# A change to a kernel

A Trainium2 kernel in raw Bass. Each change is traced through the code before it is run; then its result is given, and at the end why.

## The inputs

From the reference program:

~~~python
kernel_name = 'mk_gnn_resnorm_d1_gnn_r8_697fc6'
~~~

The reference program's inputs, by name, type and shape:

~~~text
x: float32 [6250, 256]
src: int32 [100000]
dst: int32 [100000]
L0_gnn_Wq: float32 [256, 256]
L0_gnn_bq: float32 [256]
L0_gnn_Wk: float32 [256, 256]
L0_gnn_bk: float32 [256]
L0_gnn_Wv: float32 [256, 256]
L0_gnn_bv: float32 [256]
L0_gnn_Wp: float32 [256, 256]
L0_gnn_bp: float32 [256]
L0_gnn_ln_g: float32 [256]
L0_gnn_ln_b: float32 [256]
L0_gnn_W1: float32 [1024, 256]
L0_gnn_b1: float32 [1024]
L0_gnn_W2: float32 [256, 1024]
L0_gnn_b2: float32 [256]
~~~

## The kernel

This version passes the check below. Parts that the changes do not touch are left out, as marked.

~~~python
import concourse.bass as bass
from concourse import mybir
from contextlib import ExitStack
P = 128
C, H = 256, 8
HD = C // H
HIDDEN = 4 * C
KC = C // P
FC = HIDDEN // P
ACC = C + H
KVW = 2 * C + H
TILES = 4
SLOTS = 8
HALF_TURN = SLOTS // 2
# ... lines 15 to 17 left out
PAIR_TILES = 2 * TILES
# ... lines 19 to 25 left out
ROOT_SHARE = float(C) ** -0.5
ROOT_STEPS = 3 + 3 + 5 + 1
NORM_STEPS = 2 + ROOT_STEPS
ROOT_MAGIC = float(0x5F3759DF)
NO_NODE = 1 << 20
SB = 2 * P
# ... lines 32 to 35 left out
CHECK_STEPS = 13
NODE_WEIGHTS_FROM = 16
BIAS_SPLIT = (14, 16, 18)
X_TILE = TILES - 1
# ... lines 40 to 52 stand in the diff
    PAIRS = BATCHES // 2
    TURNS = -(-(BATCHES + 3) // SLOTS)
    LOOPED = max(TURNS - 7, 0) // 2
    LOOP_FROM = 6 if LOOPED else TURNS - 1
    X_TURN = 2 if LOOPED else TURNS
    X_EARLY = X_FIRST + X_ODD
# ... lines 59 to 64 stand in the diff
    Q_UNITS = EARLY_Q + TURNS - 1
    Q_CHECKED = (PAIRS - 2) // 4
    ROWS = UNITS * SB
    KV_HALVES = sum(kv_halves(u) for u in range(UNITS))
    SUPERBLOCKS = -(-nodes // SB)
    FIRST_ROWS = nodes - (SUPERBLOCKS - 1) * SB
# ... lines 71 to 73 left out
def kv_halves(u):
    return 1 if u * SB + P >= NODES else 2
def x_turn(turn):
    return not isinstance(turn, int) or X_TURN <= turn < LOOP_FROM + 2 * LOOPED
def x_early(turn, i):
    p = 4 * turn + i // 2 if isinstance(turn, int) else X_ODD
    return X_FIRST + p if p < X_ODD else None
def x_tiles(turn, i):
    if not isinstance(turn, int):
        return (X_TILE,) if i == X_SLOT else ()
    return tuple(t for u, b, t in X_TILES if (u, b) == (turn, i))
def x_index(turn, i):
# ... lines 86 to 96 stand in the diff
    f32, f32r, i32 = mybir.dt.float32, mybir.dt.float32r, mybir.dt.int32
    ALU, ACT, AX = mybir.AluOpType, mybir.ActivationFunctionType, mybir.AxisListType
    kv_dram = nc.dram_tensor("kv_rows", [KV_HALVES * P, 2 * C], f32).ap()
    q_dram = nc.dram_tensor("q_rows", [Q_UNITS * SB, 2 * C], f32r).ap()
    q_rows_dram = q_dram.bitcast(f32)
    agg_dram = nc.dram_tensor("agg_rows", [ROWS, ACC], f32).ap()
    ctx, early = ExitStack(), ExitStack()
    with ctx:
        def sb(name, shape, dt=f32, stack=ctx):
            return stack.enter_context(nc.sbuf_tensor(name, shape, dt))
        def sem(name):
            return ctx.enter_context(nc.semaphore(name))
# ... lines 109 to 117 left out
        xq_sb = sb("xq_sb", [P, KC, SB])
# ... lines 119 to 125 left out
        b1_sb = sb("b1_sb", [P, FC])
        general_flag = sb("general_flag", [1, 1], i32)
        bases_sb = sb("bases_sb", [P, PAIRS + 1], i32)
        dloc = sb("dloc", [P, EDGE_COLS])
# ... lines 130 to 138 stand in the diff
        onehotT = sb("onehotT", [P, 4, 2 * P], f32r)
        onehot = sb("onehot", [P, 4, PAIR_TILES, WIN])
        qwin = sb("qwin", [P, 4, 2, C], f32r)
        acc_sb = sb("acc_sb", [P, 2, ACC])
# ... lines 143 to 155 left out
        hT = sb("hT", [P, KC, SB])
        hid = sb("hid", [P, FC, SB])
# ... lines 158 to 165 left out
        g_dst_sb = sb("g_dst_sb", [P, HALF], i32)
        g_dloc = sb("g_dloc", [P, HALF])
        bias_in = sb("bias_in", [1, 5 * C], f32, early)
        bias_lo = sb("bias_lo", [1, 5 * C], f32r, early)
        dst_sb = sb("dst_sb", [P, EDGE_COLS], i32, early)
        beyond = sb("beyond", [P, EDGE_COLS], f32, early)
        parts = sb("parts", [P, 3, PAIR_TILES + 1], f32, early)
        tile_start = sb("tile_start", [P, 2, TILES], f32, early)
        wkv_sb = sb("wkv_sb", [P, 2, KC, 2 * C], f32r, early)
        bkv_sb = sb("bkv_sb", [P, 2 * C], f32, early)
        xT_sb = sb("xT_sb", [P, X_SLOTS, KC, SB], f32, early)
        xT_parts = sb("xT_parts", [P, 2, 2, KC, SB], f32r, early)
        kv_out = sb("kv_out", [P, ST_SLOTS, 2, 2 * C], f32, early)
        early.close()
        kv = sb("kv", [P, SLOTS, TILES, KVW])
        prod = sb("prod", [P, 2, TILES * C])
        staged = sb("staged", [P, 2, ACC])
        clipped = sb("clipped", [P, 2, TILES * H])
        score = sb("score", [P, 2, TILES * H])
# ... lines 185 to 188 left out
        bank7 = ctx.enter_context(nc.psum_tensor("bank7", [P, 512], f32))
# ... lines 190 to 207 left out
        s_mm = sem("kv_projected")
# ... lines 209 to 226 left out
        s_kv = [sem(f"kv_in{t}") for t in range(SLOTS)]
        s_xsrc = sem("x_sources_in")
        s_xe = sem("early_x_rows_in")
        s_xg = sem("x_rows_in")
        s_xrow = sem("x_tile_copied")
        s_xkv = sem("x_kv_ready")
        s_xgT = sem("x_rows_transposed")
        s_xgTc = sem("x_columns_copied")
        s_xkvm = sem("x_rows_projected")
# ... lines 236 to 243 left out
        s_part = sem("tiles_summed")
# ... lines 245 to 308 left out
        def x_rows(k):
            if k >= X_EARLY:
                return xg[:, k - X_EARLY]
            return hid[:, k] if k < FC else z[:, k - FC]
        def exists(n, count):
            return 0 <= n < count if isinstance(n, int) else True
        def turns(eng, body):
            for turn in range(LOOP_FROM):
                body(turn, turn // 2, turn % 2)
            if LOOPED:
                with eng.Fori(LOOP_FROM // 2, LOOP_FROM // 2 + LOOPED) as r:
                    body(2 * r, r, 0)
                    body(2 * r + 1, r, 1)
            for turn in range(LOOP_FROM + 2 * LOOPED, TURNS):
                body(turn, turn // 2, turn % 2)
        def gathered(n):
            if not isinstance(n, int) or n < SLOTS:
                return TILES
            return sum((n // 2 * PAIR_TILES + 2 * t + n % 2) * P < EDGES for t in range(TILES))
        def moments_done(turn):
            return turn + max(turn - 2, 0) if isinstance(turn, int) else 2 * turn - 2
        def pairs_needed(s):
            return min(4 * s + 3, PAIRS) if isinstance(s, int) else 4 * s + 3
# ... lines 332 to 351 left out
        def gather_rows(rows, index):
            return nc.gpsimd.indirect_dma_start(
                out=rows, out_offset=None, in_=kv_dram,
                in_offset=bass.IndirectOffsetOnAxis(ap=index, axis=0))
# ... lines 356 to 363 left out
        def wv_transposes(bank=bank6):
# ... lines 365 to 369 left out
        def copy_wvT(bank=bank6):
            return nc.scalar.activation(wvT[:], bank[:], ACT.Copy)
# ... lines 372 to 401 left out
        def h_transposes():
            for k in range(KC):
                for a in range(2):
                    last = nc.tensor.transpose(bank7[:, k * SB + a * P:k * SB + (a + 1) * P],
                                               hn[:, a, k * P:(k + 1) * P], ident[:])
            return last
        def scale_hT():
            for k in range(KC):
                last = nc.scalar.activation(hT[:, k], bank7[:, k * SB:(k + 1) * SB], ACT.Identity,
                                            scale=lngb_sb[:, k, 0:1], bias=lngb_sb[:, k, 1:2])
            return last
        def ffn1_pair(pair, bank=bank7):
            for j in range(2):
                f = 2 * pair + j
                for k in range(KC):
                    last = nc.tensor.matmul(bank[:, j * SB:(j + 1) * SB],
# ... lines 418 to 420 left out
        def bias_pair(pair, bank=bank7):
            for j in range(2):
                f = 2 * pair + j
                last = nc.scalar.activation(hid[:, f], bank[:, j * SB:(j + 1) * SB], ACT.Identity,
# ... lines 425 to 428 left out
        def ffn2_part(fs, bank=bank6):
# ... lines 430 to 437 left out
        def output_sum(bank=bank6):
# ... lines 439 to 444 left out
        def inverse_roots(tiles, step):
            y, v, half, r, t, shift = (root[:, tiles, c:c + 1] for c in range(6))
            step(nc.vector.tensor_scalar(v, mv[:, tiles, 1:2], EPS, None, ALU.add))
            step(nc.vector.tensor_scalar(half, v, -0.5, None, ALU.mult),
                 nc.vector.tensor_scalar(t.bitcast(i32), v.bitcast(i32), 1, None, ALU.logical_shift_right))
            step(nc.vector.tensor_scalar(y.bitcast(i32), t.bitcast(i32), -1.0, ROOT_MAGIC, ALU.mult, ALU.add))
# ... lines 451 to 469 left out
        def node_rows(s, dram, rows):
            if isinstance(s, int) and s == 0:
                return dram[0:FIRST_ROWS, :], rows[0:FIRST_ROWS, 0]
            return dram[bass.ds((s - 1) * SB + FIRST_ROWS, SB), :].rearrange("(a p) n -> p a n", p=P), rows[:]
# ... lines 474 to 484 left out
        def _(sp):
# ... lines 486 to 489 left out
            def load_unit(u):
# ... lines 491 to 493 left out
                sp.dma_start(xT_sb[:, u % X_SLOTS], xT[:, u * SB:(u + 1) * SB].rearrange("(k p) n -> p k n", p=P))\
# ... lines 495 to 508 left out
            def load_destination_rows(turn, t):
                cols = bass.ds(turn * (SLOTS * P) + t * (HALF_TURN * P), HALF_TURN * P)
# ... lines 511 to 520 left out
            sp.dma_start(x_src_sb[:], x_src).then_inc(s_xsrc, 16)
# ... lines 522 to 524 left out
            for u in range(UNITS):
                halves = kv_halves(u)
                sp.wait_ge(s_kvb, 2 * u + halves)
                sp.dma_start(kv_dram[u * SB:u * SB + halves * P, :].rearrange("(a p) n -> p a n", p=P),
# ... lines 529 to 542 left out
            def store_early_q(e):
                sp.wait_ge(s_qb, 2 * e + 2)
                sp.dma_start(q_rows_dram[e * SB:(e + 1) * SB, :].rearrange("(a p) n -> p a n", p=P),
                             unit_parts(early_q[e]))\
                    .then_inc(s_qst, 16)
            def first_q_windows():
                sp.wait_ge(s_qb, 2)
                for i in range(TILES):
# ... lines 551 to 553 left out
            def pair_base(p):
                sp.sem_inc(s_gate_sp, 1)
                return sp.value_load(bases_sb[0:1, bass.ds(p, 1)], min_val=0, max_val=NODES - 1)
            def load_q_windows(p, slot):
                if exists(p - 4, PAIRS):
                    sp.wait_ge(s_qe, 2 * p - 6)
                base = pair_base(p)
                for i in range(TILES):
                    sp.dma_start(row_parts(qwin[WIN * i:WIN * (i + 1), slot]),
                                 q_rows_dram[bass.ds(base + WINDOW_STARTS[i], WIN), :])\
                        .then_inc(s_qwin[slot], 16)
            def load_next_rows(turn, t):
# ... lines 566 to 574 stand in the diff
                    .then_inc(s_src[buffer], 16)
            def load_q_unit(turn):
                if exists(turn - 1, Q_UNITS - EARLY_Q):
                    sp.wait_ge(f_qm, 2 * turn - 1)
                    sp.sem_inc(s_gate_sp, 1)
                sp.dma_start(xq_sb[:], xT[:, bass.ds((turn + EARLY_Q) * SB, SB)].rearrange("(k p) n -> p k n", p=P))\
                    .then_inc(f_xq, 16)
            def store_q_unit(turn):
                sp.wait_ge(f_qb, 2 * turn + 2)
                sp.sem_inc(s_gate_sp, 1)
                sp.dma_start(q_rows_dram[bass.ds((turn + EARLY_Q) * SB, SB), :].rearrange("(a p) n -> p a n", p=P),
                             unit_parts(q_next[:]))\
                    .then_inc(f_qst, 16)
            def store_sums(p, slot):
                base = pair_base(p)
# ... lines 590 to 594 left out
                sp.dma_start(agg_dram[bass.ds(base, STORE_ROWS), :], acc_sb[FIRST_OUT:FIRST_OUT + STORE_ROWS, slot % 2])\
# ... lines 596 to 620 left out
            def edges(turn, r, parity):
                for i in range(SLOTS):
                    n = SLOTS * turn + i
                    done = 4 * turn + i // 2 - 2
                    if i == 0 and exists(turn - 1, Q_UNITS - EARLY_Q):
                        sp.wait_ge(f_qst, 16 * turn)
                    elif i == 0 and isinstance(turn, int) and turn > 0:
                        sp.wait_ge(f_qst, 16 * (Q_UNITS - EARLY_Q))
                    if i % 2 == 1 and exists(done, PAIRS):
                        store_sums(done, (i // 2 + 2) % 4)
                    if i % 2 == 0 and exists(4 * turn + i // 2 + 2, PAIRS):
                        load_q_windows(4 * turn + i // 2 + 2, (i // 2 + 2) % 4)
# ... lines 633 to 639 stand in the diff
                        load_q_unit(turn + 1)
                    if i == 1 and exists(turn - 4, SUPERBLOCKS):
                        store_nodes(turn - 4)
                    if i == 2 and exists(turn - 1, SUPERBLOCKS):
# ... lines 644 to 646 left out
                    if i == 5 and isinstance(turn, int) and turn == TURNS - 1:
# ... lines 648 to 660 left out
            for s in range(max(TURNS - 4, 0), SUPERBLOCKS - 1):
                store_nodes(s)
            for a in range(2):
                sp.wait_ge(f_out, SUPERBLOCKS + a)
                first = (last - 1) * SB + FIRST_ROWS + a * P
                sp.dma_start(out[first:first + P, :], y_out[:, a]).then_inc(f_st, 16)
            sp.wait_ge(f_st, 16 * (SUPERBLOCKS + 1))
            def general():
                sp.sem_inc(g_turn, 1)
                def window(w):
                    sp.wait_ge(g_turn, w * (HALVES * HALF) + 1)
                    sp.sem_inc(s_gate_sp, 1)
                    sp.dma_start(row_parts(qwin[:, 0]), q_rows_dram[bass.ds(w * P, P), :]).then_inc(g_q, 16)
                def group(n, g):
                    sp.wait_ge(g_turn, n * HALF + 1)
                    sp.sem_inc(s_gate_sp, 1)
                    sp.dma_start(src_sb[:, 0], edge_src[:, bass.ds(g * HALF, HALF)]).then_inc(g_src, 16)
                    sp.dma_start(g_dst_sb[:], edge_dst[:, bass.ds(g * HALF, HALF)]).then_inc(g_dst, 16)
                def store(w):
                    sp.wait_ge(g_turn, (w + 1) * (HALVES * HALF) + 1)
                    sp.sem_inc(s_gate_sp, 1)
                    sp.dma_start(agg_dram[bass.ds(w * P, P), :], acc_sb[:, 0]).then_inc(g_st, 16)
# ... lines 683 to 698 left out
        def _(pool):
# ... lines 700 to 702 left out
            nc.gpsimd.iota(iota_row[:], [[1, P]], base=0, channel_multiplier=0,
                           allow_small_or_imprecise_dtypes=True).then_inc(s_const, 1)
            nc.gpsimd.iota(iota_col[:], [[0, 1]], base=0, channel_multiplier=1,
                           allow_small_or_imprecise_dtypes=True).then_inc(s_const, 1)
            nc.gpsimd.memset(one_col[:], 1.0).then_inc(s_const, 1)
            nc.gpsimd.iota(node_ends[:], [[SB, CHECKED]], base=FIRST_ROWS, channel_multiplier=0,
                           allow_small_or_imprecise_dtypes=True).then_inc(s_const, 1)
            nc.gpsimd.iota(q_ends[:], [[SB, Q_CHECKED]], base=EARLY_Q * SB - STORE_ROWS, channel_multiplier=0,
                           allow_small_or_imprecise_dtypes=True).then_inc(s_const, 1)
            pool.wait_ge(s_const, 7)
            for i in range(TILES):
                if i:
                    pool.wait_ge(s_placer, i)
                nc.gpsimd.iota(place_row[WIN * i:WIN * (i + 1), :], [[0, 1]], base=WINDOW_STARTS[i],
                               channel_multiplier=1, allow_small_or_imprecise_dtypes=True).then_inc(s_placer, 1)
            nc.gpsimd.memset(one_rows[:].bitcast(f32), 1.0).then_inc(s_const, 1)
            pool.wait_ge(s_ident, 1)
            pool.wait_ge(s_placer, TILES)
# ... lines 721 to 728 stand in the diff
                    .then_inc(s_xe if k < X_EARLY else s_xg, 16)
            pool.wait_ge(s_chk, 8)
            pool.wait_ge(s_lo, 16)
            for t in range(min(ST_SLOTS, UNITS)):
                pool.wait_ge(s_kvst[t], 16 * (-(-(UNITS - t) // ST_SLOTS)))
            def edges(turn, r, parity):
                for i in range(SLOTS):
                    n = SLOTS * turn + i
                    buffer = 2 * parity + i // 4
                    if not exists(n, BATCHES):
# ... lines 739 to 745 stand in the diff
                            pool.sem_inc(s_gate_pool, 1)
                        if t == 2 and exists(n - SUM_LAG, BATCHES):
                            pool.wait_ge(s_part, n - SUM_LAG + 1)
                            pool.sem_inc(s_gate_pool, 1)
                        gather_rows(kv[:, i, t, 0:2 * C], src_sb[:, buffer, col:col + 1]).then_inc(s_kv[i], 16)
            turns(pool, edges)
            def general():
                def group(n, g):
                    pool.wait_ge(g_src, 16 * (n + 1))
                def tile(m, n, i):
                    pool.wait_ge(g_turn, m + 1)
                    pool.sem_inc(s_gate_pool, 1)
                    gather_rows(kv[:, 0, 0, 0:2 * C], src_sb[:, 0, i:i + 1]).then_inc(g_kv[i], 16)
# ... lines 759 to 761 left out
        def _(pe):
# ... lines 763 to 781 left out
            for u in range(UNITS):
                if u:
                    pe.wait_ge(s_xlo, u + 1)
                for a in range(kv_halves(u)):
# ... lines 786 to 788 left out
                    if n == 0:
                        first_rows(quad[:, 0, :]).then_inc(s_mm, 1)
# ... lines 791 to 794 left out
                    ) for k in range(KC)]).then_inc(s_mm, 1)
            def project_early_q(e):
                n = KV_HALVES + e
# ... lines 798 to 805 left out
            def subtract_early_q(e):
                pe.wait_ge(s_qb, 2 * e + 1)
                subtract_rounded(quad[:, (KV_HALVES + e) % 4], early_q[e]).then_inc(s_qm, 1)
# ... lines 809 to 813 left out
            def q_rows(n, slot, p, uses):
# ... lines 815 to 819 left out
                for part in range(2):
                    for i in range(TILES):
# ... lines 822 to 825 left out
            def sums(n, slot, p):
# ... lines 827 to 829 left out
                for i in range(TILES):
                    last = nc.tensor.matmul(bank4[WIN * i:WIN * (i + 1), 0:ACC],
                                            onehot[:, slot // 2, TILES * (slot % 2) + i, :], kv[:, slot, i, C:KVW],
                                            start=(slot % 2 == 0 and (i > 0 or not exists(p - 1, PAIRS))),
                                            stop=(slot % 2 == 1), skip_group_check=(i == 0))
                last.then_inc(s_part, 1)
# ... lines 836 to 845 left out
            def transpose_x(k, rows, bank=bank7, col=0):
                for j in range(KC):
                    last = nc.tensor.transpose(bank[:, col + j * P:col + (j + 1) * P], rows[:, j * P:(j + 1) * P], ident[:])
                last.then_inc(s_xgT, 1)
            def project_x(k, columns, bank=bank7):
                pe.wait_ge(s_xgTc, k + 1)
                bias_matmul(bank[:], BKV)
                for j in range(KC):
# ... lines 854 to 859 stand in the diff
                pe.wait_ge(s_lo, 16)
                pe.wait_ge(s_xq, EARLY_Q)
                project_early_q(0)
                pe.wait_ge(s_xe, 16 * X_EARLY)
                transpose_x(0, x_rows(0), bank7, 0)
                transpose_x(1, x_rows(1), bank7, SB)
# ... lines 866 to 870 left out
                project_x(0, hT[:, :, 0:P])
                subtract_early_q(1)
                pe.wait_ge(s_xgTc, X_FIRST)
                project_x(1, hT[:, :, P:SB], bank4)
                pe.wait_ge(s_kvb, KV_HALVES)
                pe.wait_ge(s_qb, 2 * EARLY_Q)
                q_rows(0, 0, 0, 1)
                pe.wait_ge(s_xkv, 1)
                project_x(2, xgT)
# ... lines 880 to 886 left out
            def project_out(s):
                pe.wait_ge(f_wvTc, s + 1)
                if isinstance(s, int) and s == 0:
# ... lines 890 to 896 left out
            def ffn1(s, pair):
                pe.wait_ge(f_hT, s + 1)
                if pair == 0 and isinstance(s, int) and s == 0:
# ... lines 900 to 903 left out
            def ffn2(s, part):
                if part == 0 and isinstance(s, int) and s == 0:
# ... lines 906 to 915 left out
            def edges(turn, r, parity):
                for i in range(SLOTS):
                    n = SLOTS * turn + i
                    if exists(n + 1, BATCHES):
                        q_rows(n + 1, (i + 1) % SLOTS, 4 * turn + (i + 1) // 2, turn + (i + 1) // SLOTS + 1)
# ... lines 921 to 935 stand in the diff
                early_x = x_early(turn, i)
                if early_x and i % 2 == 0:
                    pe.wait_ge(s_xkv, early_x)
                    transpose_x(early_x, x_rows(early_x))
                if early_x and i % 2 == 1:
                    project_x(early_x, xgT)
# ... lines 942 to 952 stand in the diff
                    pe.wait_ge(f_qb, 2 * turn + 1)
                    subtract_rounded(bank6, q_next).then_inc(f_qm, 1)
                if i == 3 and exists(turn - 1, SUPERBLOCKS):
                    transpose_wv(turn - 1)
                if i == 4 and exists(turn - 1, SUPERBLOCKS):
                    project_out(turn - 1)
                if i == 7 and not ends and exists(turn - 1, SUPERBLOCKS):
                    transpose_h(turn - 1)
                if i >= 5 and not ends and exists(turn - 2, SUPERBLOCKS):
                    ffn2(turn - 2, i - 5)
# ... lines 963 to 993 left out
            for a, bank in enumerate((bank5, bank6)):
                rows = bank[:, 0:C]
                bias_matmul(rows, B2)
                for f in range(FC):
                    if a == 0:
                        pe.wait_ge(f_tail, FC + f + 1)
                    done = nc.tensor.matmul(rows, hid[:, f, a * P:(a + 1) * P], w2_sb[:, f * C:(f + 1) * C],
                                            start=False, stop=(f == FC - 1))
                done.then_inc(f_f2, 1)
            def general():
                def tile(m, n, i):
# ... lines 1005 to 1011 left out
                    nc.tensor.matmul(bank5[:, 0:ACC], distance[:, 0:P], kv[:, 0, 0, C:KVW], start=True, stop=True)\
# ... lines 1013 to 1017 left out
                def nodes(s):
                    done = GENERAL_STEPS * s
                    pe.wait_ge(g_node, done + 3)
                    wv_transposes().then_inc(g_node, 1)
                    pe.wait_ge(g_node, done + 5)
                    out_projection().then_inc(g_node, 1)
                    done = done + 8 + NORM_STEPS + 1
                    pe.wait_ge(g_node, done)
                    h_transposes().then_inc(g_node, 1)
                    for pair in range(FC // 2):
                        pe.wait_ge(g_node, done + 2 + 2 * pair)
                        ffn1_pair(pair).then_inc(g_node, 1)
                    pe.wait_ge(g_node, done + 3 + FC)
# ... lines 1031 to 1034 left out
        def _(act):
            def x_high(u):
                act.wait_ge(s_x[u % X_SLOTS], 16 * (u // X_SLOTS + 1))
                if u >= 2:
                    act.wait_ge(s_mm, 2 * u - 2)
                nc.scalar.activation(xT_parts[:, u % 2, 0], xT_sb[:, u % X_SLOTS], ACT.Copy).then_inc(s_xhi, 1)
            def weight_high(t):
                act.wait_ge(s_w[t], 16)
                nc.scalar.activation(wkv_sb[:, 0, t], wqkv_in[:, t, C:3 * C], ACT.Copy).then_inc(s_whi, 1)
# ... lines 1044 to 1047 left out
            for u in range(1, UNITS):
                x_high(u)
                for e in range(EARLY_Q):
                    if u == min(e + 2, UNITS - 1):
                        nc.scalar.activation(early_x[e], xT_sb[:, e], ACT.Copy).then_inc(s_xq, 1)
                if u == min(BIAS_SPLIT[0], UNITS - 1):
                    act.wait_ge(s_rows, 16 * 3)
                    nc.scalar.activation(bias_rows[0:1], bias_in[:], ACT.Copy).then_inc(s_bias, 1)
            def transposed_onehots(p, slot, uses):
# ... lines 1057 to 1059 left out
                nc.scalar.activation(distance[:], dst_rows[:, slot // 2, slot % 2 * 2 * P:(slot % 2 + 1) * 2 * P],
                                     ACT.Abs, bias=minus_start[:, bass.ds(p, 1)]).then_inc(s_dist, 1)
# ... lines 1062 to 1065 left out
            def exponent(n, slot):
# ... lines 1067 to 1069 left out
                first = EX_COL + slot % 2 * TILES * H
                nc.scalar.activation(bank5[:, first:first + TILES * H], clipped[:, slot % 2], ACT.Exp, scale=SCALE)
                nc.scalar.activation(kv[:, slot, :, 2 * C:KVW],
                                     clipped[:, slot % 2].rearrange("p (i h) -> p i h", h=H),
                                     ACT.Exp, scale=SCALE).then_inc(s_exp, 1)
            def stage(p, slot):
                act.wait_ge(s_part, 2 * p + 2)
                if exists(p - 2, PAIRS):
                    act.wait_ge(s_mrg, p - 1)
                nc.scalar.activation(staged[:, slot % 2], bank4[:, 0:ACC], ACT.Copy).then_inc(s_stc, 1)
            def copy_sums(p, slot):
# ... lines 1081 to 1083 left out
                nc.scalar.activation(acc_sb[:, slot % 2], bank4[:, 0:ACC], ACT.Copy).then_inc(s_accc, 1)
            def select_carry(p, slot):
                nc.scalar.activation(place[:, slot % 2, 0:1], carry_all[:, bass.ds(p, 1)], ACT.Copy).then_inc(s_csel, 1)
            def copy_q(turn):
# ... lines 1088 to 1090 left out
                nc.scalar.activation(q_next[:, :, 0], q_of(bank6[:]), ACT.Copy).then_inc(f_qb, 1)
            def copy_q_rest(turn):
                act.wait_ge(f_qm, 2 * turn + 2)
                nc.scalar.activation(q_next[:, :, 1], q_of(bank6[:]), ACT.Copy).then_inc(f_qb, 1)
            def copy_x_rows(turn):
# ... lines 1096 to 1106 stand in the diff
            def copy_x_kv(k, batch, tile, bank=bank7):
                turn, i = batch
                act.wait_ge(s_xkvm, k + 1)
                if exists(turn - 1, TURNS):
                    act.wait_ge(s_part, SLOTS * (turn - 1) + i + 1)
                nc.scalar.activation(kv[:, i, tile, 0:2 * C], bank[:], ACT.Copy).then_inc(s_xkv, 1)
            def early_q_part(e, part):
                act.wait_ge(s_qm, 2 * e + part + 1)
                nc.scalar.activation(early_q[e][:, :, part], q_of(quad[:, (KV_HALVES + e) % 4]), ACT.Copy)\
                    .then_inc(s_qb, 1)
            def first_x_columns():
                act.wait_ge(s_xgT, 2)
                nc.scalar.activation(hT[:].rearrange("p k (a n) -> p a k n", n=P),
                                     bank7[:].rearrange("p (a k n) -> p a k n", k=KC, n=P), ACT.Copy).then_inc(s_xgTc, 2)
            def third_x_columns():
                act.wait_ge(s_xgT, 3)
                nc.scalar.activation(xgT[:].rearrange("p k n -> p (k n)"), bank4[:, 0:KC * P], ACT.Copy)\
                    .then_inc(s_xgTc, 1)
            def first_x_tiles():
# ... lines 1126 to 1129 left out
                for k, (turn, i, tile) in enumerate(X_TILES[0:X_FIRST]):
                    copy_x_kv(k, (turn, i), tile, (bank7, bank4, bank7)[k])
            def row_moments(rows, first, steps):
                tiles = slice(first, first + 2)
                for a in range(2):
                    done = nc.scalar.activation(hn[:, a], rows[:, a], ACT.Copy,
                                                accum_out=row_sums[:, first + a:first + a + 1])
                done.then_inc(f_sum, 1)
                act.wait_ge(f_sum, steps + 1)
                nc.scalar.activation(mv[:, tiles, 0], row_sums[:, tiles], ACT.Copy, scale=1.0 / C)
                nc.scalar.activation(minus_mean[:, tiles], row_sums[:, tiles], ACT.Copy, scale=-ROOT_SHARE / C)\
                    .then_inc(f_sum, 1)
                act.wait_ge(f_sum, steps + 2)
                for a in range(2):
                    done = nc.scalar.activation(hn[:, a], rows[:, a], ACT.Square, scale=ROOT_SHARE,
                                                bias=minus_mean[:, first + a:first + a + 1],
                                                accum_out=mv[:, first + a, 1:2])
                done.then_inc(f_mom, 1)
# ... lines 1148 to 1178 left out
            def gelu(s, fs=range(FC)):
                act.wait_ge(f_ev, 4 * s + 4)
                done = gelu_hidden(fs)
                if fs.stop == FC:
                    done.then_inc(f_gelu, 1)
            def last_gelus(s):
                act.wait_ge(f_f2, s)
                for f in range(FC):
# ... lines 1187 to 1199 stand in the diff
                    copy_q_rest(turn)
                if i + 4 == X_SLOT and x_turn(turn):
                    copy_x_rows(turn)
# ... lines 1203 to 1209 stand in the diff
                    copy_wv(turn - 1)
                if i == 4 and not ends and exists(turn - 2, SUPERBLOCKS):
                    gelu(turn - 2)
                if i == 1 and not ends and exists(turn - 3, SUPERBLOCKS):
                    z_moments(turn)
                if i == 5 and not ends and exists(turn - 1, SUPERBLOCKS):
                    x2_moments(turn)
                if i == 7 and not ends and exists(turn - 1, SUPERBLOCKS):
                    scale_h(turn - 1)
                if i == 7 and exists(turn - 3, SUPERBLOCKS):
                    norm_out(turn - 1)
            def edges(turn, r, parity):
                for i in range(SLOTS):
                    n = SLOTS * turn + i
                    if exists(n - 1, BATCHES):
                        exponent(n - 1, (i - 1) % SLOTS)
                    done = 4 * turn + i // 2 - 2
                    if i % 2 == 0 and exists(done, PAIRS):
                        copy_sums(done, (i // 2 + 2) % 4)
                    if i % 2 == 0 and exists(done + 1, PAIRS):
# ... lines 1230 to 1236 stand in the diff
                        gelu(SUPERBLOCKS - 3, range(FC // 2, FC))
                    if i % 2 == 0 and exists(4 * turn + i // 2 + 2, PAIRS):
                        transposed_onehots(4 * turn + i // 2 + 2, (i // 2 + 2) % 4, turn + i // 4 + 1)
# ... lines 1240 to 1242 left out
            nc.scalar.activation(minus_ident[:], ident[:], ACT.Copy, scale=-1.0)
# ... lines 1244 to 1247 left out
            nc.scalar.activation(bank5[:, IOTA_COL:IOTA_COL + WIN], iota_row[:, 0:WIN], ACT.Copy).then_inc(s_iota, 1)
# ... lines 1249 to 1272 left out
            def general():
                def tile(m, n, i):
                    act.wait_ge(g_ohT, m + 1)
                    nc.scalar.activation(onehotT[:, 0, 0:P], bank4[:, 0:P], ACT.Copy).then_inc(g_ohTc, 1)
                    act.wait_ge(g_clip, m + 1)
                    nc.scalar.activation(kv[:, 0, 0, 2 * C:KVW], clipped[:, 0, 0:H], ACT.Exp, scale=SCALE)\
                        .then_inc(g_exp, 1)
                general_tiles(act, tile=tile)
                def nodes(s):
                    done = GENERAL_STEPS * s
                    act.wait_ge(g_node, done + 4)
                    copy_wvT().then_inc(g_node, 1)
                    done = done + 8 + NORM_STEPS + 1
                    act.wait_ge(g_node, done + 1)
                    scale_hT().then_inc(g_node, 1)
                    for pair in range(FC // 2):
                        act.wait_ge(g_node, done + 3 + 2 * pair)
                        bias_pair(pair).then_inc(g_node, 1)
                    act.wait_ge(g_node, done + 2 + FC)
# ... lines 1292 to 1295 left out
        def _(dve):
# ... lines 1297 to 1300 left out
            def add_biases(u):
                for a in range(kv_halves(u)):
                    n = 2 * u + a
                    dve.wait_ge(s_mm, n + 1)
# ... lines 1305 to 1320 left out
            def copy_last_pair(kind, values):
                for odd in range(2):
                    full = (LAST_TILES + 1 - odd) // 2
                    cols = slice(TILES * odd, TILES * odd + full)
                    if full:
                        done = nc.vector.tensor_copy(parts[:, kind, cols],
                                                     values[:, last_pair + cols.start:last_pair + cols.stop])
                if REST and LAST_TILES < PAIR_TILES:
                    c = TILES * (LAST_TILES % 2) + LAST_TILES // 2
                    done = nc.vector.tensor_copy(parts[0:REST, kind, c:c + 1],
                                                 values[0:REST, last_pair + c:last_pair + c + 1])
                return done
            def check_step(k):
# ... lines 1334 to 1338 left out
                if k == 1:
                    dve.wait_ge(s_dloc, 1)
                    dve.wait_ge(s_placer, TILES)
                    for i in range(TILES):
                        nc.vector.memset(tile_start[:, :, i], float(WINDOW_STARTS[i])).then_inc(s_tstart, 1)
                    dve.wait_ge(s_tstart, TILES)
# ... lines 1345 to 1373 left out
                if k == 11:
                    dve.wait_ge(s_chk, 2)
                    for kind, values, op in kinds:
                        done = nc.vector.tensor_reduce(margins[:, (0, 2, 1)[kind]:(0, 2, 1)[kind] + 1], parts[:, kind],
                                                       AX.X, op)
                    done.then_inc(s_chk, 3)
# ... lines 1380 to 1425 left out
            def onehots(p, slot):
                if exists(p - 1, PAIRS):
                    dve.wait_ge(s_exp, 2 * p - 1)
                if exists(p - 4, PAIRS):
                    dve.wait_ge(s_part, 2 * p - 6)
                nc.vector.tensor_tensor(onehot[:, slot],
                                        dloc[:, bass.ds(p * PAIR_TILES, PAIR_TILES)].unsqueeze(2)
                                        .broadcast_to([P, PAIR_TILES, WIN]),
# ... lines 1434 to 1443 stand in the diff
                nc.vector.tensor_tensor(prod[:, slot % 2].rearrange("p (i c) -> p i c", c=C), kv[:, slot, :, 0:C],
                                        quad[:, :, 0:C], ALU.mult).then_inc(s_prod, 1)
            def scores(n, slot):
                dve.wait_ge(s_prod, n + 1)
# ... lines 1448 to 1457 left out
            def weight(n, slot):
                dve.wait_ge(s_exp, n + 1)
                first = EX_COL + slot % 2 * TILES * H
                nc.vector.tensor_tensor(kv[:, slot, :, C:2 * C].rearrange("p i (h d) -> p i h d", d=HD),
                                        kv[:, slot, :, C:2 * C].rearrange("p i (h d) -> p i h d", d=HD),
                                        bank5[:, first:first + TILES * H].rearrange("p (i h) -> p i h", h=H)
                                        .unsqueeze(3).broadcast_to([P, TILES, H, HD]),
# ... lines 1465 to 1521 left out
            def node_steps(turn, i):
                ends = isinstance(turn, int) and turn == TURNS - 1
                if i == 1 and exists(turn - 2, SUPERBLOCKS):
                    residual_twice(turn - 2)
                if i == 3 and exists(turn - 1, SUPERBLOCKS):
                    normalise(turn - 1)
                if i == 5 and exists(turn - 1, SUPERBLOCKS):
                    residual(turn - 1)
                if i == 5 and ends:
                    norm_moments(turn - 1)
                if i == 6 and exists(turn - 1, SUPERBLOCKS):
                    if not ends:
                        dve.wait_ge(f_mom, moments_done(turn))
                    norm_roots(turn - 1)
            def edges(turn, r, parity):
                for i in range(SLOTS):
                    n = SLOTS * turn + i
# ... lines 1539 to 1545 stand in the diff
                        weight(n - 2, (i - 2) % SLOTS)
                    if i != 5:
                        node_steps(turn, i)
                    if exists(n, BATCHES):
                        scores(n, i)
                    if i == 5:
                        node_steps(turn, i)
# ... lines 1553 to 1577 left out
            def general():
# ... lines 1579 to 1595 left out
                def tile(m, n, i):
# ... lines 1597 to 1600 left out
                    nc.vector.tensor_tensor(prod[:, 0, 0:C], kv[:, 0, 0, 0:C], quad[:, 0, 0:C], ALU.mult)\
# ... lines 1602 to 1609 left out
                    nc.vector.tensor_tensor(kv[:, 0, 0, C:2 * C].rearrange("p (h d) -> p h d", d=HD),
                                            kv[:, 0, 0, C:2 * C].rearrange("p (h d) -> p h d", d=HD),
                                            kv[:, 0, 0, 2 * C:KVW].unsqueeze(2).broadcast_to([P, H, HD]),
# ... lines 1613 to 1648 left out
def kernel(**inputs):
# ... lines 1650 to 1655 left out
    fill = EDGE_COLS * P - EDGES
    src = np.concatenate([a["src"], np.zeros(fill, a["src"].dtype)])
    dst = np.concatenate([a["dst"], np.full(fill, NO_NODE, a["dst"].dtype)])
    order = np.arange(EDGE_COLS).reshape(PAIRS, TILES, 2).transpose(0, 2, 1).reshape(-1)
    tiles_dst = dst.reshape(EDGE_COLS, P)[order]
    rows_dst = np.full((TURNS * SLOTS, TILES, P), NO_NODE, dst.dtype)
    rows_dst[:BATCHES] = tiles_dst.reshape(BATCHES, TILES, P)
    firsts = np.minimum(np.arange(PAIRS) * PAIR_TILES * P, EDGES - 1)
    bases = np.concatenate([np.zeros(1, dst.dtype), dst[firsts[1:]], np.full(1, NODES - 1, dst.dtype)])
# ... lines 1665 to 1671 stand in the diff
        "b_rows": np.concatenate([a[p + "bp"], a[p + "b2"], a[p + "bk"], a[p + "bv"], a[p + "bq"]])[None],
        "ln_gb": np.stack([a[p + "ln_g"], a[p + "ln_b"]], axis=1).reshape(KC, P, 2).transpose(1, 0, 2),
        "w1T": a[p + "W1"].T, "b1": a[p + "b1"].reshape(FC, P).T,
        "w2T": a[p + "W2"].T,
        "edge_src": np.concatenate([src.reshape(EDGE_COLS, P)[order].T, np.zeros((P, 4 * HALF), src.dtype)], axis=1),
        "edge_dst": tiles_dst.T,
        "edge_dstT": np.repeat(rows_dst.transpose(1, 0, 2).reshape(TILES, -1), WIN, axis=0),
# ... lines 1679 to 1689 left out
~~~

## The check

Each version is built for the chip and then run in the instruction-level simulator with its race detector on. The run must end, and the outputs must be finite and agree with the reference within bounds. A version can fail by a data race, a semaphore race, a deadlock, NaN or inf, wrong values, a read of memory that it has not written, or a refusal by the build. The simulator fills memory that was never written with NaN and refuses most reads of bytes that still belong to an earlier tile.

## Change 1, to the kernel above

~~~diff
--- before.py
+++ after.py
@@ -40,13 +40,14 @@
 X_FIRST = 3
 X_ODD = 7
 X_SLOT = 7
+SECOND_SLOT = 6
 EX_COL = 0
 IOTA_COL = 2 * TILES * H
 GENERAL_STEPS = 15 + FC + 2 * NORM_STEPS
 def configure(nodes, edges):
     global NODES, EDGES, BATCHES, PAIRS, TURNS, HALVES, EDGE_COLS, FULL_TILES, REST
     global UNITS, ROWS, SUPERBLOCKS, FIRST_ROWS, WINDOWS, CHECKED, Q_UNITS, Q_CHECKED, LAST_TILES
-    global KV_HALVES, LOOPED, LOOP_FROM, X_TURN, X_TILES, X_EARLY
+    global KV_HALVES, LOOPED, LOOP_FROM, X_TURN, X_TILES, X_EARLY, X_SECOND, X_ROWS
     NODES, EDGES = nodes, edges
     HALVES = -(-edges // (P * HALF))
     BATCHES = HALVES * HALF // TILES
@@ -59,6 +60,8 @@
     X_TILES = [(0, 0, 3), (0, 1, 2), (0, 1, 3)]
     X_TILES += [divmod(2 * p + 5, SLOTS) + (X_TILE,) for p in range(X_ODD)]
     X_TILES += [(turn, X_SLOT, X_TILE) for turn in range(TURNS) if x_turn(turn)]
+    X_SECOND = [(turn, SECOND_SLOT, X_TILE) for turn in range(TURNS) if second_x(turn, turn % 2)]
+    X_ROWS = len(X_TILES) + len(X_SECOND)
     EDGE_COLS = BATCHES * TILES
     FULL_TILES, REST = divmod(edges, P)
     UNITS = max(-(-(nodes + STORE_ROWS) // SB), EARLY_Q)
@@ -86,11 +89,19 @@
     if not isinstance(turn, int):
         return turn + (x_index(LOOP_FROM, i) - LOOP_FROM)
     return max(k for k, (u, b, t) in enumerate(X_TILES) if (u, b) == (turn, i))
-def kv_done(turn, i):
+def second_x(turn, parity):
+    return parity == 1 and x_turn(turn)
+def second_tiles(turn, i, parity):
+    return 1 if i == SECOND_SLOT and second_x(turn, parity) else 0
+def x_count(turn, r):
+    return x_index(turn, X_SLOT) + (r - 1 if not isinstance(r, int) or r else 0)
+def kv_done(turn, i, r, parity):
     if isinstance(turn, int):
-        return sum(16 * (TILES - len(x_tiles(u, i))) for u in range(turn + 1))
-    each = 16 * (TILES - len(x_tiles(turn, i)))
-    return turn * each + (kv_done(LOOP_FROM, i) - LOOP_FROM * each)
+        return sum(16 * (TILES - len(x_tiles(u, i)) - second_tiles(u, i, u % 2)) for u in range(turn + 1))
+    even = 16 * (TILES - len(x_tiles(turn, i)))
+    both = 2 * even - 16 * second_tiles(turn, i, 1)
+    base = kv_done(LOOP_FROM, i, LOOP_FROM // 2, 0) - LOOP_FROM // 2 * both
+    return r * both + (base + parity * (both - even))
 configure(6250, 100000)
 def gnn_program(nc, xT, x, x_src, w_qkvT, b_kv, wpT, b_rows, ln_gb, w1T, b1, w2T, edge_src, edge_dst, edge_dstT,
                 bases, out):
@@ -130,9 +141,11 @@
         carry_all = sb("carry_all", [P, PAIRS])
         margins = sb("margins", [P, 6])
         least = sb("least", [1, 4])
-        xg = sb("xg", [P, max(len(X_TILES) - X_EARLY, 1), C])
+        xg = sb("xg", [P, max(X_ROWS - X_EARLY, 1), C])
         xgT = sb("xgT", [P, KC, P])
-        x_src_sb = sb("x_src_sb", [P, len(X_TILES)], i32)
+        second_rows = sb("second_rows", [P, C])
+        second_columns = sb("second_columns", [P, KC, P])
+        x_src_sb = sb("x_src_sb", [P, X_ROWS], i32)
         src_sb = sb("src_sb", [P, 4, HALF], i32)
         dst_rows = sb("dst_rows", [P, 2, HALF_TURN * P], i32)
         distance = sb("distance", [P, 2 * P])
@@ -566,9 +579,9 @@
                 sp.wait_ge(s_ohT, 4 * turn + 2 * t + 2)
                 sp.sem_inc(s_gate_sp, 1)
                 load_destination_rows(turn + 1, t)
-            def load_sources(turn, parity, t):
+            def load_sources(turn, r, parity, t):
                 for b in range(4):
-                    sp.wait_ge(s_kv[4 * t + b], kv_done(turn, 4 * t + b))
+                    sp.wait_ge(s_kv[4 * t + b], kv_done(turn, 4 * t + b, r, parity))
                     sp.sem_inc(s_gate_sp, 1)
                 buffer = 2 * parity + t
                 sp.dma_start(src_sb[:, buffer], edge_src[:, bass.ds((2 * turn + (4 + t)) * HALF, HALF)])\
@@ -633,7 +646,7 @@
                     if i % 4 == 0 and exists(turn + 1, TURNS):
                         load_next_rows(turn, i // 4)
                     if i % 4 == 3 and (not isinstance(turn, int) or 2 * turn + 4 + i // 4 < HALVES):
-                        load_sources(turn, parity, i // 4)
+                        load_sources(turn, r, parity, i // 4)
                     if i == 4 and exists(turn, Q_UNITS - EARLY_Q):
                         store_q_unit(turn)
                     if i == 4 and exists(turn + 1, Q_UNITS - EARLY_Q):
@@ -721,8 +734,8 @@
             nc.gpsimd.affine_select(out=ident[:], in_=ident[:], compare_op=ALU.not_equal, fill=1.0,
                                     base=0, pattern=[[-1, P]], channel_multiplier=1).then_inc(s_const, 1)
             pool.wait_ge(s_xsrc, 16)
-            for k in range(len(X_TILES)):
-                pool.wait_ge(s_mm, min(4 + 14 * k // 9, KV_HALVES))
+            for k in range(X_ROWS):
+                pool.wait_ge(s_mm, min(4 + 14 * k // 13, KV_HALVES))
                 nc.gpsimd.indirect_dma_start(
                     out=x_rows(k), out_offset=None, in_=x,
                     in_offset=bass.IndirectOffsetOnAxis(ap=x_src_sb[:, k:k + 1], axis=0))\
@@ -739,7 +752,7 @@
                         continue
                     if i % 4 == 0:
                         pool.wait_ge(s_src[buffer], 16 * (r + 1))
-                    for t in range(gathered(n) - len(x_tiles(turn, i))):
+                    for t in range(gathered(n) - len(x_tiles(turn, i)) - second_tiles(turn, i, parity)):
                         col = (i % 4) * TILES + t
                         if t == 0 and exists(n - Q_LAG, BATCHES):
                             pool.wait_ge(s_qe, n - Q_LAG + 1)
@@ -854,6 +867,11 @@
                     last = nc.tensor.matmul(bank[:], columns[:, j], wqkv_in[:, j, C:3 * C], start=False,
                                             stop=(j == KC - 1))
                 last.then_inc(s_xkvm, 1)
+            def transpose_second(turn, r):
+                pe.wait_ge(s_xrow, x_count(turn, r) + 2 - X_EARLY)
+                transpose_x(None, second_rows, bank7, SB)
+            def project_second(turn, r):
+                project_x(x_count(turn, r) + 1, second_columns)
             def first_rows_of_edges():
                 pe.wait_ge(s_w[KC], 16)
                 pe.wait_ge(s_bias, 2)
@@ -921,15 +939,21 @@
                     if i % 2 == 0 and exists(4 * turn + i // 2 - 2, PAIRS):
                         merge(4 * turn + i // 2 - 2, (i // 2 + 2) % 4)
                     if i != 5:
-                        node_steps(turn, i)
+                        node_steps(turn, i, r)
+                    if i + 3 == X_SLOT and second_x(turn, parity):
+                        transpose_second(turn, r)
                     if exists(n - 2, BATCHES):
                         sums(n - 2, (i - 2) % SLOTS, 4 * turn + (i - 2) // 2)
+                    if i + 3 == X_SLOT and second_x(turn, parity):
+                        project_second(turn, r)
+                    if i + 2 == X_SLOT and second_x(turn, parity):
+                        pe.wait_ge(s_xkv, x_count(turn, r) + 1)
                     if i == 5:
-                        node_steps(turn, i)
+                        node_steps(turn, i, r)
             def last_ffn1(s, pair, bank):
                 pe.wait_ge(f_hT, s + 1)
                 ffn1_pair(pair, quad[:, bank]).then_inc(f_f1, 1)
-            def node_steps(turn, i):
+            def node_steps(turn, i, r):
                 ends = isinstance(turn, int) and turn == TURNS - 1
                 if i <= 3 and exists(turn - 2, SUPERBLOCKS):
                     ffn1(turn - 2, i)
@@ -942,11 +966,11 @@
                 if i + 3 == X_SLOT and x_turn(turn):
                     if exists(turn - 2, SUPERBLOCKS):
                         pe.wait_ge(f_ev, 4 * (turn - 1))
-                    k = x_index(turn, X_SLOT)
-                    pe.wait_ge(s_xrow, k - X_EARLY + 1)
+                    k = x_count(turn, r)
+                    pe.wait_ge(s_xrow, k + (1 - X_EARLY))
                     transpose_x(k, distance)
                 if i + 2 == X_SLOT and x_turn(turn):
-                    project_x(x_index(turn, X_SLOT), xgT)
+                    project_x(x_count(turn, r), xgT)
                 if i == 1 and exists(turn, Q_UNITS - EARLY_Q):
                     project_q(turn)
                 if i == 2 and exists(turn, Q_UNITS - EARLY_Q):
@@ -1096,11 +1120,23 @@
                 k = x_index(turn, X_SLOT)
                 act.wait_ge(s_ohT, 4 * turn + 4)
                 if isinstance(turn, int) and turn == X_TURN:
-                    act.wait_ge(s_xg, 16 * (len(X_TILES) - X_EARLY))
+                    act.wait_ge(s_xg, 16 * (X_ROWS - X_EARLY))
                 nc.scalar.activation(distance[:], xg[:, bass.ds(k - X_EARLY, 1), :].rearrange("p k n -> p (k n)"),
                                      ACT.Copy).then_inc(s_xrow, 1)
-            def copy_x_columns(k):
-                act.wait_ge(s_xgT, k + 1)
+            def copy_second_rows(turn, r):
+                act.wait_ge(s_xgT, x_count(turn, r))
+                nc.scalar.activation(second_rows[:], xg[:, bass.ds(r + (len(X_TILES) - X_EARLY - 1), 1), :]
+                                     .rearrange("p k n -> p (k n)"), ACT.Copy).then_inc(s_xrow, 1)
+            def copy_second_columns(turn, r):
+                act.wait_ge(s_xgT, x_count(turn, r) + 2)
+                nc.scalar.activation(second_columns[:].rearrange("p k n -> p (k n)"), bank7[:, SB:SB + KC * P], ACT.Copy)\
+                    .then_inc(s_xgTc, 1)
+            def copy_second_kv(turn, r):
+                act.wait_ge(s_xkvm, x_count(turn, r) + 1)
+                act.wait_ge(s_part, SLOTS * (turn - 1) + SECOND_SLOT + 1)
+                nc.scalar.activation(kv[:, SECOND_SLOT, X_TILE, 0:2 * C], bank7[:], ACT.Copy).then_inc(s_xkv, 1)
+            def copy_x_columns(k, transposed=1):
+                act.wait_ge(s_xgT, k + transposed)
                 act.wait_ge(s_xkvm, k)
                 nc.scalar.activation(xgT[:].rearrange("p k n -> p (k n)"), bank7[:, 0:KC * P], ACT.Copy)\
                     .then_inc(s_xgTc, 1)
@@ -1187,13 +1223,13 @@
                     act.wait_ge(f_f1, 4 * s + f // 2 + 1)
                     nc.scalar.activation(hid[:, f], quad[:, (2, 3, 0, 1)[f // 2], f % 2 * SB:(f % 2 + 1) * SB],
                                          ACT.Gelu, bias=b1_sb[:, f:f + 1]).then_inc(f_tail, 1)
-            def node_steps(turn, i):
+            def node_steps(turn, i, r, parity):
                 ends = isinstance(turn, int) and turn == TURNS - 1
                 early_x = x_early(turn, i)
                 if early_x and i % 2 == 1:
                     copy_x_kv(early_x, X_TILES[early_x][0:2], X_TILE)
                 if i + 1 == X_SLOT and x_turn(turn):
-                    copy_x_kv(x_index(turn, X_SLOT), (turn, X_SLOT), X_TILE)
+                    copy_x_kv(x_count(turn, r) + second_tiles(turn, SECOND_SLOT, parity), (turn, X_SLOT), X_TILE)
                 if i == 2 and exists(turn, Q_UNITS - EARLY_Q):
                     copy_q(turn)
                 if i == 3 and exists(turn, Q_UNITS - EARLY_Q):
@@ -1203,7 +1239,7 @@
                 if early_x and i % 2 == 0:
                     copy_x_columns(early_x)
                 if i + 3 == X_SLOT and x_turn(turn):
-                    copy_x_columns(x_index(turn, X_SLOT))
+                    copy_x_columns(x_count(turn, r), 2 if second_x(turn, parity) else 1)
                 if i <= 3 and exists(turn - 2, SUPERBLOCKS):
                     ffn1_bias(turn - 2, i)
                 if i == 3 and exists(turn - 1, SUPERBLOCKS):
@@ -1230,7 +1266,13 @@
                         select_carry(done + 1, (i // 2 + 3) % 4)
                     if isinstance(turn, int) and n == BATCHES:
                         gelu(SUPERBLOCKS - 3, range(FC // 2))
-                    node_steps(turn, i)
+                    if i + 2 == X_SLOT and second_x(turn, parity):
+                        copy_second_kv(turn, r)
+                    node_steps(turn, i, r, parity)
+                    if i + 4 == X_SLOT and second_x(turn, parity):
+                        copy_second_rows(turn, r)
+                    if i + 3 == X_SLOT and second_x(turn, parity):
+                        copy_second_columns(turn, r)
                     if i % 2 == 1 and exists(done + 1, PAIRS):
                         stage(done + 1, (i // 2 + 3) % 4)
                     if isinstance(turn, int) and n == BATCHES + 1:
@@ -1434,10 +1476,14 @@
                                         bank5[:, IOTA_COL:IOTA_COL + WIN].unsqueeze(1)
                                         .broadcast_to([P, PAIR_TILES, WIN]),
                                         ALU.is_equal)
-            def products(n, slot, turn):
-                dve.wait_ge(s_kv[slot], kv_done(turn, slot) - 16 * (TILES - gathered(n)))
+            def products(n, slot, turn, r, parity):
+                dve.wait_ge(s_kv[slot], kv_done(turn, slot, r, parity) - 16 * (TILES - gathered(n)))
                 if x_tiles(turn, slot):
-                    dve.wait_ge(s_xkv, x_index(turn, slot) + 1)
+                    early = isinstance(turn, int) and (turn < X_TURN or slot != X_SLOT)
+                    done = x_index(turn, slot) if early else x_count(turn, r) + second_tiles(turn, SECOND_SLOT, parity)
+                    dve.wait_ge(s_xkv, done + 1)
+                if second_tiles(turn, slot, parity):
+                    dve.wait_ge(s_xkv, x_count(turn, r) + 1)
                 dve.wait_ge(s_qe, n + 1)
                 if exists(n - 2, BATCHES):
                     dve.wait_ge(s_score, n - 1)
@@ -1539,7 +1585,7 @@
                     if exists(n - 1, BATCHES):
                         clip(n - 1, (i - 1) % SLOTS)
                     if exists(n, BATCHES):
-                        products(n, i, turn)
+                        products(n, i, turn, r, parity)
                     if i % 2 == 0 and exists(4 * turn + i // 2, PAIRS):
                         onehots(4 * turn + i // 2, i // 2)
                     if exists(n - 2, BATCHES):
@@ -1665,7 +1711,7 @@
     arrays = {
         "xT": np.concatenate([x.T, np.zeros((C, (Q_UNITS + 1) * SB - NODES), x.dtype)], axis=1),
         "x": x,
-        "x_src": src.reshape(EDGE_COLS, P)[order][[(SLOTS * turn + i) * TILES + t for turn, i, t in X_TILES]].T,
+        "x_src": src.reshape(EDGE_COLS, P)[order][[(SLOTS * turn + i) * TILES + t for turn, i, t in X_TILES + X_SECOND]].T,
         "w_qkvT": np.concatenate([a[p + "Wq"], a[p + "Wk"], a[p + "Wv"]], axis=0).T,
         "b_kv": np.concatenate([a[p + "bk"], a[p + "bv"]])[None],
         "wpT": a[p + "Wp"].T,
~~~

### Trace

1. Hunks in order.
- Constants: SECOND_SLOT=6, X_SECOND, X_ROWS.
- Helpers: second_x, second_tiles, x_count, and a kv_done that now takes r and parity.
- SBUF: xg and x_src_sb widen; second_rows and second_columns are new.
- SP: load_sources passes r into kv_done.
- Pool: X_ROWS prologue gathers with a new s_mm pace; one fewer gather in slot 6 of odd turns 3 to 23.
- PE: transpose_second and project_second on bank7; a wait on s_xkv at i=5; x_count replaces x_index.
- ACT: copy_second_rows, copy_second_columns, copy_second_kv; changed counts in copy_x_columns and copy_x_kv.
- DVE: products waits by the new counts.
- Host: x_src gains the X_SECOND columns.

2. Sizes. HALF is on a left-out line; src_sb holds four batches of TILES per buffer, so 16 fits. Then HALVES=49, BATCHES=196, PAIRS=98, TURNS=25, LOOPED=9, LOOP_FROM=6, X_TURN=2. `X_TURN <= turn < LOOP_FROM + 2 * LOOPED` gives turns 2 to 23. X_TILES has 3+7+22=32 entries and X_EARLY=10. X_SECOND covers odd turns 3 to 23, 11 entries, so X_ROWS=43. configure is called after second_x is defined and sets LOOPED and X_TURN before using it.

3. Is every gathered row the one later read? Host columns 32 to 42 are turns 3,5,...,23, slot 6, tile 3. x_rows puts k=32 at xg[:,22]. copy_second_rows reads `r + (len(X_TILES) - X_EARLY - 1)` = r+21: turn 3 (r=1) gives 22, turn 13 (r=6) gives 27, turn 23 (r=11) gives 32, the last of xg's 33 rows. The wait at turn 2 is 16*33, matching the 33 gathers that increment s_xg, and ACT stands after it. Bytes are written before their first read.

4. Do the s_kv counts match the gathers? Pool runs `range(gathered(n) - len(x_tiles(turn, i)) - second_tiles(turn, i, parity))`: slot 6 in an odd turn from 3 to 23 issues tiles 0, 1, 2 (+48), else +64. Symbolic kv_done for slot 6: even=64, both=112; at r=3, parity 0 it equals the direct sum through turn 6; parity 1 adds 48; the next r adds 112 in total. Slot 7: even=48, both=96, unchanged. Turn 24 uses the direct sum, second_x false there, less the missing tail tiles. Tiles t=0 and t=2 still run, so Pool's gates remain. The counts agree.

5. Do the x ordinals stay in step? x_count is x_index plus r-1. Turn 2: 10. Turn 3: 11, with the second at 12. Turn 4: 13. Turn 5: 14 and 15. Turn 23: 31+10=41, second 42, 43 in all. For s_xrow: turn 2 makes 1, turn 3 makes 2 then 3; PE waits 11+(1-10)=2 and 11+2-10=3; turn 4 waits 4. These match.

6. Is bank7 safe in an odd turn, say 3?
- PE at i=4: `transpose_x(k, distance)` fills columns 0:256 (s_xgT=12), then transpose_second fills 256:512 (13).
- ACT: copy_x_columns waits `k + transposed` = 13, so its read does not meet the second PE write in the same bank; s_xgTc becomes 12, then copy_second_columns makes 13.
- PE: project_second calls project_x(12,...) and waits s_xgTc>=13, so both ACT reads have finished before the bias matmul overwrites the bank. s_xkvm becomes 12.
- ACT at i=5: copy_second_kv waits s_xkvm>=12, s_xkv becomes 12.
- PE at i=5: waits s_xkv>=12, then project_x(11, xgT) writes; s_xkvm=13.
- ACT at i=6: copy_x_kv with ordinal 12 waits 13; s_xkv=13.
Each PE/ACT switch on the bank has a wait. The Trainium skill's PSUM page says two engines on one bank and quadrant collide even at disjoint columns, and the 13 in copy_x_columns is what prevents that.

7. The earlier and later users of bank7. ffn1 ends at i=3, and PE waits `f_ev, 4 * (turn - 1)` before the first transpose; the second follows it in PE order. At i=7 transpose_h writes bank7; its body is left out. PE's `q_rows(n + 1...)` at i=7 refills the quad banks that products(slot 7) reads, and products waits s_xkv through 13; the wait line in q_rows is not printed. The change leaves the regular copy's place at i=6 ahead of that, so nothing new opens there.

8. WAR on the new buffers. second_rows: at turn 5 ACT waits s_xgT>=14, covering ordinals 0 to 13, hence turn 3's transposes. second_columns: copy_second_kv in turn 3 already waited for s_xkvm=12, so its matmul had completed. xgT: `s_xkvm, k` with k=14 in turn 5 covers every prior projection. kv slot 6 tile 3: copy_second_kv waits s_part >= 8*(turn-1)+7, the sums of the previous batch in that slot, the last readers.

9. Does DVE see the row? products slot 6 waits s_xkv>=12, slot 7 waits 11+1+1=13. Turn 2 slot 7: 10+0+1=11. Turn 2 slot 1 is early: index 9, wait 10. Correct.

10. Can a cycle form? ACT at i=3 waits s_xgT for earlier turns only. ACT at i=4 waits PE's two transposes, which need only ACT's i=3 rows and f_ev. PE then waits ACT's i=4 copies; before them ACT runs exponent(slot 3), copy_sums fed by PE's merge earlier at i=4, and gelu on its own earlier biases. sums(slot 2) on PE needs exponent issued at ACT i=3. PE at i=5 waits ACT i=5, which waits exponent(slot 4), from q_rows issued at PE i=3. DVE slot 6 products wait ACT i=5 and q_rows from PE i=5; PE reaches i=6 without needing slot 6 first. No cycle appears.

11. Build. transpose_x ignores k, so None is harmless. Operands are fp32 SBUF to PSUM on PE, and ACT copies; all legal. x_count adds two loop expressions, 2r+1+8 and r-1, linear in the same register. SBUF grows by 11264+1024+1024+44=13356 bytes per partition; the total cannot be formed from the printed declarations. The new s_mm pace, 4+14*42//13=49, stays capped at KV_HALVES, so it cannot hang.

12. Weighing: counts, buffers and order close. The riskiest access is the second transpose sharing bank7 with the copy of the first; `act.wait_ge(s_xgT, k + transposed)` and the s_xgTc>=13 wait close it. What remains is the unprinted space total and lines using the old indices. A pass is forecast.

Verdict before the run: it passes the check (chance of passing: 82 in 100).

### Result

The version passed the check. It also gave the right result on a Trainium2 chip.

## Why change 1 passed

A near version failed with a data race:

~~~text
PsumBankConflict: PSUM bank conflict (core 0): Activation READ(bank7) and the earlier PE WRITE(bank7) both use PSUM bank 7, partitions 0-31, and nothing orders them: the earlier instruction is PE instruction #837 and engine Activation is only synchronized with PE instructions through #830.
Prior Instruction I-5441 :  PE Matmult out=[dt.float32@bank7_set+384:[[512, 128], [1, 128]]] in=[dt.float32@ident_set:[[128, 128], [1, 128]], dt.float32@second_rows_set+128:[[256, 128], [1, 128]]] start_tensor_calc=True stop_tensor_calc=True is_transpose=True tile_size=(128, 128) tile_position=(0, 0)  update:S[x_rows_transposed]++1
[cut]
~~~

From that version to this one:

~~~diff
--- before.py
+++ after.py
@@ -1136,6 +1136,6 @@
                 act.wait_ge(s_part, SLOTS * (turn - 1) + SECOND_SLOT + 1)
                 nc.scalar.activation(kv[:, SECOND_SLOT, X_TILE, 0:2 * C], bank7[:], ACT.Copy).then_inc(s_xkv, 1)
-            def copy_x_columns(k):
-                act.wait_ge(s_xgT, k + 1)
+            def copy_x_columns(k, transposed=1):
+                act.wait_ge(s_xgT, k + transposed)
                 act.wait_ge(s_xkvm, k)
                 nc.scalar.activation(xgT[:].rearrange("p k n -> p (k n)"), bank7[:, 0:KC * P], ACT.Copy)\
@@ -1240,5 +1240,5 @@
                     copy_x_columns(early_x)
                 if i + 3 == X_SLOT and x_turn(turn):
-                    copy_x_columns(x_count(turn, r))
+                    copy_x_columns(x_count(turn, r), 2 if second_x(turn, parity) else 1)
                 if i <= 3 and exists(turn - 2, SUPERBLOCKS):
                     ffn1_bias(turn - 2, i)
~~~

The riskiest place is bank7 at i=4 of an odd turn. PE transposes the regular row into columns 0:256, then `transpose_x(None, second_rows, bank7, SB)` writes 256:512, while ACT copies 0:256 out. The bytes are disjoint, but the PSUM skill page gives the rule: two engines on one bank and quadrant collide whatever the columns.

`act.wait_ge(s_xgT, k + transposed)`, called with `2 if second_x(turn, parity) else 1`, holds the copy until both transposes are done: 13 in turn 3, where k=11. From there each handover is ordered: project_second waits s_xgTc>=13, copy_second_kv waits s_xkvm>=12, and PE waits s_xkv>=12 before the regular projection.

The near version waited `k + 1`, 12 in turn 3, which only the regular transpose is needed to reach. Its message shows that gap: a PE write from second_rows+128 into bank7+384 (the second half of the added transpose, PE #837) against an ACT read synchronised only through #830. The printed part does not name the reading instruction. It is copy_x_columns: its wait is all that differs between the two versions, and copy_second_columns, the next ACT read of the bank, already waits for x_count + 2. The near version on a chip: not run.

The trace in hindsight. Step 6 decided it: it set the 13 in copy_x_columns against the same-bank collision, the near version's exact fault. Step 10 is false in "before them ACT runs exponent(slot 3), copy_sums fed by PE's merge earlier at i=4, and gelu": in node_steps gelu comes after copy_x_columns and precedes only copy_second_columns; no cycle follows. Step 10 also misses a wait in "which need only ACT's i=3 rows and f_ev": on PE project_out(turn - 1), which waits f_wvTc, stands in node_steps between the two transposes; ACT calls copy_wv at i=3, ahead of its i=4 copies, so this makes no cycle either. The recounts hold: 43 rows, 13356 bytes, s_mm 49. Step 2 takes HALF as 16 from a left-out line, step 7 leaves transpose_h and a q_rows wait unprinted, and step 10 rests on left-out waits. The pass settles the space total and, for the simulator's run, those unprinted waits; the chip run gave the right result.

To carry over. When a second PE write is placed in a PSUM bank and quadrant that another engine is about to read, check that the reader's wait counts that write too or that the write waits for the read, even when the columns are disjoint.
